# A change to a kernel

A Trainium2 kernel in raw Bass. Each change is traced through the code before it is run; then its result is given, and at the end why.

## The inputs

From the reference program:

~~~python
kernel_name = 'mk_flamingo_gated_d2_seqx_r4_d9bf8c'
~~~

The reference program's inputs, by name, type and shape:

~~~text
x: float32 [8, 512, 256]
ctx_1024: float32 [8, 512, 256]
mask_BxSxS2_ik0: int32 [8, 512, 512]
g_xattn: float32 [2]
g_ffn: float32 [2]
L0_xattn_Wq: float32 [256, 256]
L0_xattn_bq: float32 [256]
L0_xattn_Wk: float32 [256, 256]
L0_xattn_bk: float32 [256]
L0_xattn_Wv: float32 [256, 256]
L0_xattn_bv: float32 [256]
L0_xattn_Wo: float32 [256, 256]
L0_xattn_bo: float32 [256]
L0_ffn_w1: float32 [1024, 256]
L0_ffn_b1: float32 [1024]
L0_ffn_w2: float32 [256, 1024]
L0_ffn_b2: float32 [256]
L1_xattn_Wq: float32 [256, 256]
L1_xattn_bq: float32 [256]
L1_xattn_Wk: float32 [256, 256]
L1_xattn_bk: float32 [256]
L1_xattn_Wv: float32 [256, 256]
L1_xattn_bv: float32 [256]
L1_xattn_qn_scale: float32 [256]
L1_xattn_qn_bias: float32 [256]
L1_xattn_kn_scale: float32 [256]
L1_xattn_kn_bias: float32 [256]
L1_xattn_vn_scale: float32 [256]
L1_xattn_vn_bias: float32 [256]
L1_xattn_Wo: float32 [256, 256]
L1_xattn_bo: float32 [256]
L1_ffn_gate_w: float32 [256, 8]
L1_ffn_gate_b: float32 [8]
L1_ffn_w1: float32 [8, 256, 1024]
L1_ffn_w3: float32 [8, 256, 1024]
L1_ffn_w2: float32 [8, 1024, 256]
~~~

## The kernel

This version passes the check below. Parts that the changes do not touch are left out, as marked.

~~~python
# ... lines 1 to 5 stand in the diff
F32R = mybir.dt.float32r
I32, U32 = mybir.dt.int32, mybir.dt.uint32
ALU, ACT, AX = mybir.AluOpType, mybir.ActivationFunctionType, mybir.AxisListType
P = 128
BATCH, SEQ, D = 8, 512, 256
T = BATCH * SEQ
NT = T // P
TPB = SEQ // P
KC = D // P
H, DH = 16, D // 16
FF = 1024
FC = FF // P
NE, TOPK = 8, 2
BLK = 256
NBLK = T * TOPK // BLK + NE - 1
ROWS = NBLK * BLK
BT = BLK // P
WIDE = D + 2
# ... lines 24 to 26 left out
class Steps:
    def __init__(self, eng, sem):
        self.eng, self.sem, self.base, self.n = eng, sem, 0, 0
    def start(self, base):
        self.base, self.n = base, 0
    def done(self, ins):
        self.n += 1
        ins.then_inc(self.sem, 1)
    def wait(self):
        self.eng.wait_ge(self.sem, self.base + self.n)
def bcast_rows(vector_ap, n):
    return vector_ap.rearrange("(a n) -> a n", a=1).broadcast_to([P, n])
def row(vector_ap):
    return vector_ap.rearrange("(a n) -> a n", a=1)
QK_A, QK_B, FOLD = 6, 5, 4
QK_OWN = DH - QK_A - QK_B
PV_OWN = 7
# ... lines 44 to 50 stand in the diff
        sb = lambda n, s, d=F32: ctx.enter_context(nc.sbuf_tensor("a_" + n, s, d))
        sem = lambda n: ctx.enter_context(nc.semaphore("a_" + n))
        two = lambda n, s, d=F32: [sb(f"{n}{p}", s, d) for p in range(2)]
        wq = sb("wq", [P, KC, D])
        wkv = sb("wkv", [P, KC, 2 * D])
        wo = sb("wo", [P, KC, D])
        bias_row = sb("bias_row", [1, 4 * D])
# ... lines 58 to 63 stand in the diff
        shift = sb("shift", [P, NT])
        cT = two("cT", [P, KC, P])
        xn = two("xn", [P, D])
        xnT = sb("xnT", [P, KC, P])
# ... lines 68 to 96 left out
        ps = ctx.enter_context(nc.psum_tensor("a_ps", [P, 8, 512], F32))
        ps_T, ps_s, ps_q, ps_y = (ps[:, n, 0:D] for n in range(4))
        ps_kv, ps_x, ps_h = (ps[:, n, :] for n in range(4, 7))
        ps_o, ps_e = ps[:, 7, 0:D], ps[:, 7, D:D + PV_OWN * H]
        x_in = [sem(f"x_in{n}") for n in range(3)]
        biases_in, w_in, f_in, g_in, z_out = sem("biases_in"), sem("w_in"), sem("f_in"), sem("g_in"), sem("z_out")
        bias_split, consts, tanh_done = sem("bias_split"), sem("consts"), sem("tanh_done")
        stats_done, rstd_done, shift_done = sem("stats_done"), sem("rstd_done"), sem("shift_done")
        c_in, c_used = [sem(f"c_in{p}") for p in range(2)], sem("c_used")
# ... lines 106 to 120 left out
        heads = lambda a, n: a.rearrange("p (i d j) -> p i d j", i=n, d=DH)
# ... lines 122 to 133 left out
        def wait(eng, semaphore, count):
            if count > 0:
                eng.wait_ge(semaphore, count)
        block = ctx.enter_context(nc.Block())
        @block.sync
        def _(sp):
            xv = x.rearrange("(t p) d -> p t d", p=P)
            k2 = lambda w: w.rearrange("(c p) n -> p c n", p=P)
            cv = ctxT.rearrange("(c p) t -> p c t", p=P)
# ... lines 143 to 150 left out
            for n, b in enumerate((bq, bk, bv, bo)):
                sp.dma_start(bias_row[:, n * D:(n + 1) * D], row(b)).then_inc(biases_in, 16)
            context(0)
            sp.dma_start(wkv[:, :, 0:D], k2(Wk)).then_inc(w_in, 16)
            sp.dma_start(wkv[:, :, D:2 * D], k2(Wv)).then_inc(w_in, 16)
            sp.dma_start(wq[:, :, :], k2(Wq)).then_inc(w_in, 16)
            sp.dma_start(wo[:, :, :], k2(Wo)).then_inc(w_in, 16)
            context(1)
            x_part(1)
            sp.dma_start(w1[:, :, :], k2(w1T)).then_inc(f_in, 16)
            sp.dma_start(w2[:, :, :], k2(w2T)).then_inc(f_in, 16)
            sp.dma_start(b1c[:, :], b1).then_inc(f_in, 16)
            sp.dma_start(b2_row[:, :], row(b2)).then_inc(f_in, 16)
            x_part(2)
            for t in range(2, NT):
                context(t)
                if t == TPB:
                    sp.wait_ge(consts, 7)
                    reps = ROWS // P // PER_ZERO
# ... lines 170 to 176 stand in the diff
            pool.dma_start(gl[:, 2:4], bcast_rows(g_ffn, 2)).then_inc(g_in, 16)
            pool.memset(ident_f[:, :], 0.0).then_inc(consts, 1)
            pool.memset(ones3[:, :], 1.0).then_inc(consts, 1)
            pool.memset(half[:, :], -0.5).then_inc(consts, 1)
            pool.wait_ge(consts, 3)
            pool.affine_select(out=ident_f[:, :], in_=ident_f[:, :], compare_op=ALU.not_equal, fill=1.0,
                               base=0, pattern=[[-1, P]], channel_multiplier=1).then_inc(consts, 1)
            pool.memset(ones_h[:, :], 1.0).then_inc(consts, 1)
            pool.memset(blank[:, :, 0:D + 1], 0.0).then_inc(consts, 1)
            pool.memset(blank[:, :, D + 1:WIDE].bitcast(I32), T).then_inc(consts, 1)
            def x_deviations(n):
                tiles = span(PARTS_OF_X[n])
                pool.wait_ge(stats_done, n + 1)
                pool.tensor_tensor(mu_rs[:, 1, tiles], eps_t[:, tiles], half[:, tiles], ALU.pow).then_inc(rstd_done, 1)
                pool.wait_ge(rstd_done, n + 1)
                pool.tensor_tensor(shift[:, tiles], shift[:, tiles], mu_rs[:, 1, tiles], ALU.mult).then_inc(shift_done, 1)
# ... lines 193 to 407 left out
        def _(dve):
            steps = Steps(dve, chain)
            def x_stats(n):
                tiles = PARTS_OF_X[n]
                dve.wait_ge(x_in[n], 16)
                for t in tiles:
                    steps.done(tile_stats(dve, X, stats, t))
                steps.wait()
                for t in tiles:
                    steps.done(dve.bn_aggr(mu_rs[:, :, t], stats[:, t, :]))
# ... lines 418 to 433 stand in the diff
                                             keys(k_sb[t % 2][:, 0:QK_OWN * H], QK_OWN), ALU.mult))
                steps.wait()
                wait(dve, s_ps, t - 1)
                dve.tensor_reduce(own_s[t % 2][:, :], own_qk[:, :].rearrange("p (n d) -> p n d", d=QK_OWN), AX.X, ALU.add)\
                    .then_inc(own_made, 1)
            def largest(t):
# ... lines 440 to 443 left out
                dve.tensor_tensor(sm[:, :].rearrange("p (i j) -> p i j", i=H), s3, wide(mx), ALU.subtract).then_inc(s_ready, 1)
# ... lines 445 to 462 left out
            def update(t):
                dve.wait_ge(y_ps, t + 1)
                dve.scalar_tensor_tensor(out=X[:, t, :], in0=ps_y, scalar=tg[:, 0:1], in1=X[:, t, :],
                                         op0=ALU.mult, op1=ALU.add).then_inc(y_used, 1)
                dve.wait_ge(y_used, t + 1)
                steps.done(tile_stats(dve, X, stats, t))
            def f_update(t):
                dve.wait_ge(f_out, t + 1)
                dve.tensor_tensor(X[:, t, :], ps_y, X[:, t, :], ALU.add).then_inc(f_used, 1)
                dve.wait_ge(f_used, t + 1)
                tile_stats(dve, X, stats, t)
            def f_layernorm(b):
# ... lines 475 to 478 left out
                steps.done(dve.tensor_scalar(shift[:, pair], mu_rs[:, 0, pair], -1.0, None, ALU.mult))
                dve.tensor_scalar(eps_t[:, pair], mu_rs[:, 1, pair], 1e-5, None, ALU.add).then_inc(f_stats, 1)
            def f_low(b):
                dve.wait_ge(x_high, b + 1)
# ... lines 483 to 489 stand in the diff
                if block_of(t, 4) is not None:
                    f_low(block_of(t, 4))
# ... lines 492 to 505 left out
                if t == -2:
                    x_stats(2)
# ... lines 508 to 513 stand in the diff
    return X[:, t, :]
def col(mu_rs, k, t):
    return mu_rs[:, k, t:t + 1] if isinstance(t, int) else mu_rs[:, k, bass.ds(t, 1)]
# ... lines 517 to 521 left out
def layernorm_stats(dve, steps, stats, mu_rs, var_eps, eps, stats_done, tiles):
# ... lines 523 to 525 left out
    dve.tensor_scalar_add(var_eps[:, span(tiles)], mu_rs[:, 1, span(tiles)], eps).then_inc(stats_done, 1)
# ... lines 527 to 532 left out
PARTS = 6
HROWS = PARTS * DH
MROWS = 2
# ... lines 536 to 551 stand in the diff
    return [n for n in range(NT) if split_of(n) == unit]
def group_at(unit):
    return unit // 4 if unit % 4 == 0 and 0 <= unit < NUNITS else None
def maxima_at(unit):
# ... lines 556 to 562 stand in the diff
def bank_m_events(unit):
    early, late = [], []
    if group_at(unit - 5) is not None:
# ... lines 566 to 568 left out
    if group_at(unit + 2) is not None:
        early.append(("rows", group_at(unit + 2)))
    b, u = divmod(unit, UNITS)
    if 1 <= b <= BATCH and u in (3, 4):
# ... lines 573 to 579 stand in the diff
        sem = lambda n: ctx.enter_context(nc.semaphore("x_" + n))
        two = lambda n, s, d=F32: [sb(f"{n}{p}", s, d) for p in range(2)]
        pair = lambda n: [sem(n + "0"), sem(n + "1")]
        QS = two("QS", [HROWS + MROWS, H, SEQ], BF16)
        KS = two("KS", [HROWS + MROWS, H, SEQ], BF16)
# ... lines 585 to 610 stand in the diff
        mx = two("mx", [P, 4, TPB])
        mp = two("mp", [P, TPB, MROWS, 4], BF16)
        rows = sb("rows", [MROWS * 4, SEQ], BF16)
# ... lines 614 to 616 left out
        OTn = sb("OTn", [P, GROUPS, SEQ])
        ones_k = OTn[:, 0, 0:D].bitcast(BF16)
        cT = lambda n: (parts[1][n - 2][:, 0, :, 0:2 * P].bitcast(F32) if 2 <= n < EARLY else cT_two[n % 2][:, :, :])
# ... lines 620 to 636 stand in the diff
        mq_in, mk_in = sem("mq_in"), sem("mk_in")
        q_masked, k_masked = sem("q_masked"), sem("k_masked")
        kv_ps, kv_var, kv_shift, kv_used = (sem(n) for n in ("kv_ps", "kv_var", "kv_shift", "kv_used"))
        xn_done, xT_ps, xT_sb = sem("xn_done"), sem("xT_ps"), sem("xT_sb")
# ... lines 641 to 647 stand in the diff
        st_ready, exp_done, pv_done, o_sb = sem("st_ready"), sem("exp_done"), sem("pv_done"), sem("o_sb")
        UNITS_RUN = range(FIRST_UNIT, LAST_UNIT)
        m_use, m_freed, m_before = {}, {}, {}
        last = None
        for unit in UNITS_RUN:
# ... lines 653 to 655 left out
                    if e[0] in ("spread", "output"):
                        m_freed[e] = len(m_freed) + 2
# ... lines 658 to 711 stand in the diff
                sp.dma_start(wo[at, :, :], wo4[j // 2, j % 2]).then_inc(wo_in, 16)
                sp.dma_start(v_scale[at, :], v_s[j]).then_inc(wo_in, 16)
                sp.dma_start(v_shift[at, :], v_b[j]).then_inc(wo_in, 16)
            sp.dma_start(o_row, row(bo)).then_inc(wo_in, 16)
            for unit in UNITS_RUN:
                for n in tiles_at(unit + 4):
# ... lines 718 to 734 stand in the diff
                        keep_part(b, 0)
                    if spread_of(b) == unit:
                        keep_part(b, 1)
# ... lines 738 to 763 stand in the diff
                pool.tensor_tensor(mu_rs[:, 1, tiles], var_eps[:, tiles], half[:, tiles], ALU.pow).then_inc(rstd_done, 1)
            def kv_deviations(n):
# ... lines 766 to 769 left out
                pool.tensor_tensor(nm3[p][:, 1:3], nm3[p][:, 1:3], rs3[p][:, 1:3], ALU.mult).then_inc(kv_shift, 1)
            def q_deviations(n):
# ... lines 772 to 775 left out
                pool.tensor_tensor(nm3[p][:, 0:1], nm3[p][:, 0:1], rs3[p][:, 0:1], ALU.mult).then_inc(q_shift, 1)
            def part_at(n, k):
                b, j = divmod(n, TPB)
                return parts[b % 2][k][:, :, :, j * P:(j + 1) * P].rearrange("p k c n -> p (k c) n")
# ... lines 780 to 806 stand in the diff
                    q_deviations(n)
                if unit == FIRST_UNIT + 4:
# ... lines 809 to 812 left out
                for b, j in k_masks:
                    mask_of_k(b, j)
# ... lines 815 to 821 stand in the diff
                    mm = pe.matmul(bank_of(n), cT(n)[:, c, :], wkv[:, c, :], start=(c == 0), stop=False)
                mm.then_inc(c_used, 1)
                pe.matmul(bank_of(n), ones3[:, :], bias3[:, 1:3, :].rearrange("p k n -> p (k n)"), start=False, stop=True).then_inc(kv_ps, 1)
# ... lines 825 to 830 left out
            def project_q(n):
# ... lines 832 to 835 left out
                pe.matmul(out, ones3[:, :], bias3[:, 0, :], start=False, stop=True).then_inc(q_ps, 1)
            def turn_qk(n):
                pe.wait_ge(q_used, n + 1)
                for k in range(2):
                    for c in range(KC):
                        at = 2 * k + c
                        mm = pe.transpose(bank_of(n)[:, at * P:(at + 1) * P], t_qk(n)[:, k, c * P:(c + 1) * P], ident_f[:, :])
                mm.then_inc(turned, 1)
# ... lines 844 to 850 stand in the diff
                          start=True, stop=True).then_inc(s1_ps, 1)
            def scores(unit, k):
                b, u = divmod(unit, UNITS)
                g, kc = divmod(u, TPB)
                e, h = 4 * unit + k, 4 * g + k
                if unit == 0 and k == 0:
                    pe.wait_ge(full_done, EARLY)
                if u == 0 and k == 0:
                    pe.wait_ge(k_masked, TPB * (b + 1))
                if kc == 0 and k == 0:
                    pe.wait_ge(rows_in, 16 * MROWS * (GROUPS * b + g + 1))
# ... lines 862 to 877 left out
            def bank_m(event):
# ... lines 879 to 904 left out
                else:
                    q = n % TPB
                    for g in range(GROUPS):
# ... lines 908 to 923 stand in the diff
                            turn_qk(n)
                    for m in islice(maxima, 1):
# ... lines 926 to 932 left out
                for n in tiles_at(unit):
                    project_kv(n)
# ... lines 935 to 946 stand in the diff
            def copy_xT(n):
                act.wait_ge(xT_ps, n + 1)
                act.activation(xnT(n), bank_of(n)[:, 0:D], ACT.Copy).then_inc(xT_sb, 1)
            def normalise_kv(n):
# ... lines 951 to 954 left out
                if n > EARLY:
                    act.wait_ge(turned, n)
                act.activation(t_qk(n)[:, 1, :], bank_of(n)[:, 0:D], ACT.Identity, bias=nm[:, 1:2], scale=rs[:, 1:2])
                if b > 2:
                    act.wait_ge(pv_done, UNITS * (b - 2))
                act.activation(V[b % 3][:, j, :, 0:DH].rearrange("p (e c) d -> p c e d", c=2), by_head(bank_of(n)[:, D:2 * D]),
                               ACT.Identity, bias=nm[:, 2:3], scale=rs[:, 2:3]).then_inc(kv_used, 1)
# ... lines 962 to 965 left out
            def part_at(n, k):
                b, j = divmod(n, TPB)
# ... lines 968 to 985 stand in the diff
                if k == 0:
                    wait(act, pv_done, unit - 1)
                act.activation(PT[unit % 2][:, k, :], ps_st[e % 3], ACT.Exp, scale=DH ** -0.5).then_inc(exp_done, 1)
            def copy_o(g):
# ... lines 990 to 992 left out
                act.activation(OT[:, :], ps_o, ACT.Copy).then_inc(o_sb, 1)
            def copy_rows(g):
# ... lines 995 to 1009 stand in the diff
                            middle_part(n)
                    if k == 1:
                        for n in tiles_at(unit - 2):
                            copy_xT(n)
                    if k == 2:
# ... lines 1015 to 1021 stand in the diff
                        if group_at(unit + 2) is not None:
                            copy_rows(group_at(unit + 2))
                        if group_at(unit - 4) is not None:
# ... lines 1025 to 1032 stand in the diff
            def split_bias(whole, remainder, part):
                steps.done(dve.tensor_copy(part(0), whole))
                steps.wait()
                steps.done(dve.tensor_tensor(remainder, whole, part(0), ALU.subtract))
                steps.wait()
# ... lines 1038 to 1043 stand in the diff
                                  ALU.subtract, ALU.mult).then_inc(xn_done, 1)
            def kv_stats(n):
                p = n % 4
# ... lines 1047 to 1054 left out
                dve.tensor_scalar(ve3[p][:, 1:3], mv3[p][:, 1:3, 1], 1e-6, None, ALU.add).then_inc(kv_var, 1)
# ... lines 1056 to 1076 left out
            def split_maxima(g):
# ... lines 1078 to 1083 left out
                dve.scalar_tensor_tensor(out=m[:, :, 1, :], in0=largest, scalar=-1.0, in1=m[:, :, 0, :],
                                         op0=ALU.mult, op1=ALU.subtract).then_inc(max_split, 1)
# ... lines 1086 to 1091 left out
            def divide(g):
                use = m_use["spread", g]
                dve.wait_ge(m_ready, use + 1)
                dve.tensor_tensor(OTn[:, g % GROUPS, :], OT[:, :], ps_m, ALU.mult).then_inc(m_free, 1)
            def output(t):
                use = m_use["output", t]
                dve.wait_ge(m_ready, use + 1)
                dve.scalar_tensor_tensor(out=tile_of(X, t), in0=ps_m[:, 0:D], scalar=tg[:, 1:2], in1=tile_of(X, t),
                                         op0=ALU.mult, op1=ALU.add).then_inc(m_free, 1)
# ... lines 1101 to 1108 stand in the diff
                early, late = bank_m_events(unit)
                if group_at(unit + 2) is not None:
                    split_maxima(group_at(unit + 2))
# ... lines 1112 to 1126 left out
                for what, n in late:
                    if what == "sums":
                        invert_sums(n)
                    elif what == "spread":
# ... lines 1131 to 1137 stand in the diff
                    dve.wait_ge(o_bias, 1)
                    steps.done(dve.tensor_tensor(o_row, o_row, ps_m[0:1, 0:D], ALU.add))
# ... lines 1140 to 1142 left out
                    for g in range(GROUPS):
                        dve.tensor_scalar(wo[:, g, :], wo[:, g, :], v_scale[:, g:g + 1], None, ALU.mult).then_inc(wo_scaled, 1)
def experts(nc, M1, X, tg, ident_f, stats, mu_rs, xs, out):
    gate_w, gate_b, w1, w3, w2 = M1
    with ExitStack() as ctx:
        sb = lambda n, s, d=F32: ctx.enter_context(nc.sbuf_tensor("m_" + n, s, d))
        sem = lambda n: ctx.enter_context(nc.semaphore("m_" + n))
        two = lambda n, s, d=F32: [sb(f"{n}{p}", s, d) for p in range(2)]
# ... lines 1151 to 1154 left out
        ps = ctx.enter_context(nc.psum_tensor("m_ps", [P, 8, 512], F32))
# ... lines 1156 to 1161 left out
        hi_done, lo_done = [sem(f"hi_done{n}") for n in range(3)], [sem(f"lo_done{n}") for n in range(3)]
# ... lines 1163 to 1175 left out
        def low_part(eng, j, p, n):
            eng.wait_ge(hi_done[n], j + 1)
            eng.tensor_tensor(w_lo[p][n][:, :, :], raw[n][:, :, :], w_hi[p][n][:, :, :].bitcast(F32), ALU.subtract)\
                .then_inc(lo_done[n], 1)
        rows = out.rearrange("b s d -> (b s) d")
        with ExitStack() as route:
            sb = lambda n, s, d=F32: route.enter_context(nc.sbuf_tensor("r_" + n, s, d))
            sem_ = lambda n: route.enter_context(nc.semaphore("r_" + n))
# ... lines 1184 to 1198 left out
            full = lambda n, d=F32: sb(n, [P, NT, NE], d)
# ... lines 1200 to 1214 left out
            w_in, consts, iotas = sem_("w_in"), sem_("consts"), sem_("iotas")
# ... lines 1216 to 1234 left out
            def _(pool):
# ... lines 1236 to 1241 left out
                pool.affine_select(out=before_b[:, :], in_=ones_b[:, :], compare_op=ALU.is_gt, fill=0.0,
                                   base=0, pattern=[[1, P]], channel_multiplier=-1).then_inc(consts, 1)
# ... lines 1244 to 1384 left out
        with ExitStack() as run:
            sb = lambda n, s, d=F32: run.enter_context(nc.sbuf_tensor("e_" + n, s, d))
            sem_ = lambda n: run.enter_context(nc.semaphore("e_" + n))
            two = lambda n, s, d=F32: [sb(f"{n}{p}", s, d) for p in range(2)]
# ... lines 1389 to 1589 left out
def layers(nc, x, ctxT, mask, maskT, g_xattn, g_ffn, L0, F0, L1, M1, out):
    kept = nc.dram_tensor("parts", (2, 3, 2, H // 2, DH, 2 * SEQ), BF16, kind="Internal").ap()
    xs = nc.dram_tensor("expert_in", (ROWS, WIDE), F32, kind="Internal").ap()
    with ExitStack() as ctx:
        sb = lambda n, s, d=F32: ctx.enter_context(nc.sbuf_tensor(n, s, d))
        X = sb("X", [P, NT, D])
        tg = sb("tanh_g", [P, 4])
# ... lines 1597 to 1604 stand in the diff
    import concourse.bacc as bacc
    from concourse.bass_utils import run_bass_kernel_spmd
    nc = bacc.Bacc("TRN2", target_bir_lowering=False, num_devices=1)
    arrays = {}
    def dram(name, a):
        a = np.ascontiguousarray(a)
        arrays[f"in_{name}_dram"] = a
        return nc.dram_tensor(f"in_{name}_dram", a.shape, mybir.dt.from_np(a.dtype), kind="ExternalInput").ap()
# ... lines 1613 to 1640 left out
~~~

## The check

Each version is built for the chip and then run in the instruction-level simulator with its race detector on. The run must end, and the outputs must be finite and agree with the reference within bounds. A version can fail by a data race, a semaphore race, a deadlock, NaN or inf, wrong values, a read of memory that it has not written, or a refusal by the build. The simulator fills memory that was never written with NaN and refuses most reads of bytes that still belong to an earlier tile. The race detector takes semaphore waits and drains, with what follows from them, as order. Queue order serves between TensorE's matmuls and transposes, except in the row-tile case below; on another engine it does not order a compute instruction's write after an earlier compute instruction's read, whatever the distance. It also counts as data races, when nothing orders them, two engines on one PSUM bank and 32-partition quadrant, reads included; two matmuls from different row tiles of one tiling mode into one bank and quadrant; and two Pool instructions in which different Q7 cores both read or both write the same 16 partitions, the cores being counted from each operand's start partition. A wait on an engine's compute instruction covers its earlier compute instructions. Most reads of SBUF or PSUM bytes last written under another tensor's name are refused, padding included.

## Change 1, to the kernel above

~~~diff
--- before.py
+++ after.py
@@ -1,5 +1,6 @@
 import concourse.bass as bass
 from concourse import mybir
+from collections import namedtuple
 from contextlib import ExitStack
 from itertools import islice
 F32, BF16, F16, F8 = mybir.dt.float32, mybir.dt.bfloat16, mybir.dt.float16, mybir.dt.float8e4
@@ -44,7 +45,8 @@
 PV_POOL = H - PV_OWN
 PAIR = 2 * P
 NPAIR = FC // 2
-def first_layer(nc, x, ctxT, g_xattn, g_ffn, W, F0, X, tg, ident_f, stats, mu_rs, xs_dram):
+Ahead = namedtuple("Ahead", "wq wkv cT scale4 shift4 mask_q mask_k bias3 loaded bias3_in")
+def first_layer(nc, x, ctxT, mask, maskT, g_xattn, g_ffn, W, F0, L1, X, tg, ident_f, stats, mu_rs, xs_dram, ahead):
     Wq, bq, Wk, bk, Wv, bv, Wo, bo = W
     w1T, b1, w2T, b2 = F0
     with ExitStack() as ctx:
@@ -58,6 +60,8 @@
         bias_rest = sb("bias_rest", [1, 4 * D])
         bias_parts = sb("bias_parts", [1, 3, 4 * D], BF16)
         bias3 = sb("bias3", [3, 4 * D], BF16)
+        next_row, next_rest = sb("next_row", [1, 3 * D]), sb("next_rest", [1, 3 * D])
+        next_parts = sb("next_parts", [1, 3, 3 * D], BF16)
         ones3 = sb("ones3", [3, P], BF16)
         eps_t = sb("eps", [P, NT])
         half = sb("half", [P, NT])
@@ -170,7 +174,24 @@
                     sp.dma_start(xs_dram.rearrange("(p r) d -> p (r d)", p=P).rearrange("p (k n) -> p k n", k=reps),
                                  blank[:, :, :].rearrange("p r d -> p (r d)").unsqueeze(1)
                                  .broadcast_to([P, reps, PER_ZERO * WIDE])).then_inc(z_out, 16)
+                if t == TPB + 1:
+                    for n, b in enumerate((L1[1], L1[3], L1[5])):
+                        sp.dma_start(next_row[:, n * D:(n + 1) * D], row(b)).then_inc(biases_in, 16)
+            for n in range(2):
+                sp.dma_start(ahead.cT[n][:, :, :], cv[:, :, n * P:(n + 1) * P]).then_inc(ahead.loaded, 16)
+            sp.dma_start(ahead.wkv[:, :, 0:D], k2(L1[2])).then_inc(ahead.loaded, 16)
+            sp.dma_start(ahead.wkv[:, :, D:2 * D], k2(L1[4])).then_inc(ahead.loaded, 16)
+            sp.dma_start(ahead.wq[:, :, :], k2(L1[0])).then_inc(ahead.loaded, 16)
+            sp.dma_start(ahead.scale4[:, :], L1[6]).then_inc(ahead.loaded, 16)
+            sp.dma_start(ahead.shift4[:, :], L1[7]).then_inc(ahead.loaded, 16)
+            sp.dma_start(ahead.mask_q[:, :], mask[0, 0:P, :]).then_inc(ahead.loaded, 16)
+            sp.dma_start(ahead.mask_k[:, :], maskT[0, 0:P, :]).then_inc(ahead.loaded, 16)
+            sp.wait_ge(bias_split, 2)
+            for n in range(3):
+                sp.dma_start(ahead.bias3[n:n + 1, :, :].rearrange("p k n -> p (k n)"), next_parts[:, n, :]).then_inc(ahead.bias3_in, 16)
             sp.wait_ge(z_out, 16)
+            sp.wait_ge(ahead.loaded, AHEAD)
+            sp.wait_ge(ahead.bias3_in, 3 * 16)
         @block.gpsimd
         def _(pool):
             pool.dma_start(gl[:, 0:2], bcast_rows(g_xattn, 2)).then_inc(g_in, 16)
@@ -418,16 +439,16 @@
                 steps.wait()
                 steps.done(dve.tensor_scalar(shift[:, span(tiles)], mu_rs[:, 0, span(tiles)], -1.0, None, ALU.mult))
                 dve.tensor_scalar(eps_t[:, span(tiles)], mu_rs[:, 1, span(tiles)], 1e-5, None, ALU.add).then_inc(stats_done, 1)
-            def split_biases():
-                dve.wait_ge(biases_in, 4 * 16)
-                part = lambda n: bias_parts[:, n, :]
-                steps.done(dve.tensor_copy(part(0), bias_row[:, :]))
-                steps.wait()
-                steps.done(dve.tensor_tensor(bias_rest[:, :], bias_row[:, :], part(0), ALU.subtract))
-                steps.wait()
-                steps.done(dve.tensor_copy(part(1), bias_rest[:, :]))
-                steps.wait()
-                dve.tensor_tensor(part(2), bias_rest[:, :], part(1), ALU.subtract).then_inc(bias_split, 1)
+            def split_biases(n_in, whole, remainder, parts):
+                dve.wait_ge(biases_in, n_in * 16)
+                part = lambda n: parts[:, n, :]
+                steps.done(dve.tensor_copy(part(0), whole[:, :]))
+                steps.wait()
+                steps.done(dve.tensor_tensor(remainder[:, :], whole[:, :], part(0), ALU.subtract))
+                steps.wait()
+                steps.done(dve.tensor_copy(part(1), remainder[:, :]))
+                steps.wait()
+                dve.tensor_tensor(part(2), remainder[:, :], part(1), ALU.subtract).then_inc(bias_split, 1)
             def own_scores(t):
                 dve.wait_ge(q_copied, t + 1)
                 steps.done(dve.tensor_tensor(own_qk[:, :].rearrange("p (i j d) -> p d i j", i=H, j=H), queries(ps_q[:, 0:QK_OWN * H], QK_OWN),
@@ -483,7 +504,7 @@
                 dve.tensor_tensor(x_lo[:, :, :].rearrange("p c n -> p (c n)"), ps_x,
                                   x_hi[:, :, :].bitcast(F32).rearrange("p c n -> p (c n)"), ALU.subtract).then_inc(x_low, 1)
             x_stats(0)
-            split_biases()
+            split_biases(4, bias_row, bias_rest, bias_parts)
             x_stats(1)
             dve.wait_ge(tanh_done, 1)
             for t in ROUNDS:
@@ -508,6 +529,8 @@
                 if t == -1:
                     dve.wait_ge(w1_high, 1)
                     dve.tensor_tensor(w1_lo[:, :, :], w1[:, :, :], w1_hi[:, :, :].bitcast(F32), ALU.subtract).then_inc(w1_low, 1)
+                if t == NT + 1:
+                    split_biases(7, next_row, next_rest, next_parts)
                 if within(t - 6):
                     f_update(t - 6)
 def tile_of(X, t):
@@ -536,16 +559,17 @@
 GROUPS = H // 4
 VW = DH + 1
 UNITS = GROUPS * TPB
+AHEAD = 9 * 16
 NUNITS = BATCH * UNITS
 EARLY = TPB
 Q_PARTS, K_PARTS = (0, 0, 1, 1, 0, 2), (0, 1, 0, 1, 2, 0)
-FIRST_UNIT, LAST_UNIT = -18, NUNITS + 5
+FIRST_UNIT, LAST_UNIT = -22, NUNITS + 5
 def start_of(n):
-    return FIRST_UNIT if n < EARLY else 4 * n - 30
+    return FIRST_UNIT if n < EARLY else 4 * n - 34 if n < EARLY + 3 else 4 * n - 30
 def split_of(n):
-    return FIRST_UNIT + 4 + n if n < EARLY else start_of(n) + 4
+    return start_of(n) + 4
 def spread_of(b):
-    return split_of(TPB * b + TPB - 1) + 3
+    return split_of(TPB * b + TPB - 1) + (3 if b else 1)
 def tiles_at(unit):
     return [n for n in range(NT) if start_of(n) == unit]
 def splits_at(unit):
@@ -556,7 +580,7 @@
     first = 4 * (unit + 6)
     return [m for m in range(first, first + 4) if 0 <= m < BATCH * H * TPB]
 def masks_at(unit):
-    q_at = lambda b, j: max(FIRST_UNIT, UNITS * (b - 1) - 6 + 4 * j)
+    q_at = lambda b, j: max(FIRST_UNIT + 3, UNITS * (b - 1) - 6 + 4 * j)
     k_at = lambda b, j: UNITS * (b - 1) + 4 * j
     every = [(b, j) for b in range(BATCH) for j in range(TPB)]
     return [e for e in every if q_at(*e) == unit], [e for e in every if k_at(*e) == unit]
@@ -573,7 +597,7 @@
         early.append(("output", TPB * (b - 1) + 2 * (u - 3)))
         late.append(("output", TPB * (b - 1) + 2 * (u - 3) + 1))
     return early, late
-def cross_attention(nc, ctxT, mask, maskT, L1, X, tg, ident_f, stats, mu_rs, kept):
+def cross_attention(nc, ctxT, mask, maskT, L1, X, tg, ident_f, stats, mu_rs, kept, ahead):
     Wq, bq, Wk, bk, Wv, bv, qk_s, qk_b, v_s, v_b, Wo, bo = L1
     with ExitStack() as ctx:
         sb = lambda n, s, d=F32: ctx.enter_context(nc.sbuf_tensor("x_" + n, s, d))
@@ -585,26 +609,22 @@
         V = [sb(f"V{p}", [P, TPB, H, VW]) for p in range(3)]
         bias_q = two("bias_q", [P, TPB, SEQ], BF16)
         bias_k = two("bias_k", [P, TPB, SEQ], BF16)
-        mask_q, mask_k = sb("mask_q", [P, SEQ], I32), sb("mask_k", [P, SEQ], I32)
-        wq = sb("wq", [P, KC, D])
-        wkv = sb("wkv", [P, KC, 2 * D])
+        mask_q, mask_k, wq, wkv, cT_two, bias3 = ahead.mask_q, ahead.mask_k, ahead.wq, ahead.wkv, ahead.cT, ahead.bias3
+        scale4, shift4 = ahead.scale4, ahead.shift4
         wo = sb("wo", [P, GROUPS, D])
-        bias3 = sb("bias3", [3, 3, D], BF16)
         bias3_o = sb("bias3_o", [3, D], BF16)
         ones3 = sb("ones3", [3, P], BF16)
         ident_b = sb("ident_b", [P, P], BF16)
         pick = sb("pick", [P, 4])
-        scale4, shift4 = sb("scale4", [P, 4]), sb("shift4", [P, 4])
         v_scale, v_shift = sb("v_scale", [P, GROUPS]), sb("v_shift", [P, GROUPS])
         var_eps, half = sb("eps", [P, NT]), sb("half", [P, NT])
-        cT_two = two("cT", [P, KC, P])
         x_one, t_one = sb("xn", [P, D]), sb("t", [P, 2, D])
         stats3 = [sb(f"stats3{p}", [P, 3, 6]) for p in range(4)]
         mv3 = [sb(f"mv3{p}", [P, 3, 2]) for p in range(4)]
         ve3 = [sb(f"ve3{p}", [P, 3]) for p in range(4)]
         rs3 = [sb(f"rs3{p}", [P, 3]) for p in range(4)]
         nm3 = [sb(f"nm3{p}", [P, 3]) for p in range(4)]
-        full, rest = sb("full", [P, 4, P]), sb("rest", [P, 4, P])
+        full_one, rest_one = sb("full", [P, 4, P]), sb("rest", [P, 4, P])
         parts = [[sb(f"part{k}{p}", [P, 2, 2, SEQ], BF16) for k in range(3)] for p in range(2)]
         PT = two("PT", [P, 4, SEQ])
         dump = sb("dump", [P, SEQ], BF16)
@@ -620,17 +640,16 @@
         xn = lambda n: PT[1][:, n, D:2 * D] if n < EARLY else x_one[:, :]
         xnT = lambda n: PT[1][:, n, 0:D] if n < EARLY else x_one[:, :]
         t_qk = lambda n: PT[0][:, n, :].rearrange("p (k d) -> p k d", k=2) if n < EARLY else t_one[:, :, :]
-        bias_row, bias_rest = QS[1][0:1, 0:3, :].bitcast(F32), QS[1][0:1, 3:6, :].bitcast(F32)
-        bias_part = lambda n: QS[1][0:1, 6 + 3 * n:9 + 3 * n, 0:D]
+        full = lambda n: PT[1][:, n, :].rearrange("p (k n) -> p k n", k=4) if n < EARLY else full_one[:, :, :]
+        rest = lambda n: PT[0][:, n, :].rearrange("p (k n) -> p k n", k=4) if n < EARLY else rest_one[:, :, :]
         o_row, o_rest = KS[1][0:1, 0, :].bitcast(F32), KS[1][0:1, 1, :].bitcast(F32)
         o_part = lambda n: KS[1][0:1, 2 + n, 0:D]
         ps = ctx.enter_context(nc.psum_tensor("x_ps", [P, 8, 512], F32))
         ps_st = [ps[:, n, :] for n in range(3)]
         ps_o, ps_m, ps_max, ps_p = ps[:, 3, :], ps[:, 4, :], [ps[:, 5, :], ps[:, 6, :]], ps[:, 7, :]
         bank_of = lambda n: ps_st[n - 1] if 0 < n < EARLY else ps_p
-        biases_in, bias_split, bias3_in = sem("biases_in"), sem("bias_split"), sem("bias3_in")
-        o_bias = sem("o_bias")
-        w_in, wo_in = sem("w_in"), sem("wo_in")
+        bias_split, bias3_in = sem("bias_split"), sem("bias3_in")
+        o_bias, wo_in = sem("o_bias"), sem("wo_in")
         consts, consts_v, wo_scaled = (sem(n) for n in ("consts", "consts_v", "wo_scaled"))
         chain, pool_chain, stats_done, rstd_done = sem("chain"), sem("pool_chain"), sem("stats_done"), sem("rstd_done")
         c_in, c_used = pair("c_in"), sem("c_used")
@@ -641,7 +660,7 @@
         q_ps, q_var, q_shift, q_used = (sem(n) for n in ("q_ps", "q_var", "q_shift", "q_used"))
         turned, full_done, hi_done, rest_done, mid_done, lo_done = (sem(n) for n in (
             "turned", "full_done", "hi_done", "rest_done", "mid_done", "lo_done"))
-        spread_in, hi_out, rest_out = sem("spread_in"), sem("hi_out"), sem("rest_out")
+        first_in, spread_in, hi_out, rest_out = sem("first_in"), sem("spread_in"), sem("hi_out"), sem("rest_out")
         s1_ps, s1_used = sem("s1_ps"), sem("s1_used")
         max_split, rows_sb, rows_in = sem("max_split"), sem("rows_sb"), sem("rows_in")
         m_ready, m_free, inverted = sem("m_ready"), sem("m_free"), sem("inverted")
@@ -658,54 +677,40 @@
         def wait(eng, semaphore, count):
             if count > 0:
                 eng.wait_ge(semaphore, count)
+        CONSTS = 12
         block = ctx.enter_context(nc.Block())
         @block.sync
         def _(sp):
             k2 = lambda w: w.rearrange("(c p) n -> p c n", p=P)
             cv = ctxT.rearrange("(c p) t -> p c t", p=P)
             def context(n):
-                wait(sp, c_used, n - 1 if n >= EARLY + 2 else n - 3)
+                wait(sp, c_used, n - 1 if n >= EARLY else 0)
                 sp.dma_start(cT(n), cv[:, :, n * P:(n + 1) * P]).then_inc(c_in[n % 2], 16)
             def load_mask_q(b, j):
-                wait(sp, q_masked, TPB * b + j)
+                sp.wait_ge(q_masked, TPB * b + j)
                 sp.dma_start(mask_q[:, :], mask[b, j * P:(j + 1) * P, :]).then_inc(mq_in, 16)
             def load_mask_k(b, j):
-                wait(sp, k_masked, TPB * b + j)
+                sp.wait_ge(k_masked, TPB * b + j)
                 sp.dma_start(mask_k[:, :], maskT[b, j * P:(j + 1) * P, :]).then_inc(mk_in, 16)
             def keep_part(b, part):
                 sp.wait_ge((hi_done, mid_done, lo_done)[part], TPB * (b + 1))
                 wait(sp, spread_in, 16 * 2 * PARTS * (b - 1))
                 sp.dma_start(kept[b % 2, part].rearrange("k e d n -> (e d) k n"),
                              parts[b % 2][part][:, :, :, :].rearrange("p k c n -> p k (c n)")).then_inc(rest_out if part else hi_out, 16)
-            def spread_part(b, part):
+            def spread_part(b, part, pairs, landed):
                 sp.wait_ge(*((rest_out, 32 * (b + 1)) if part else (hi_out, 16 * (b + 1))))
                 for k, (stack, order) in enumerate(((QS, Q_PARTS), (KS, K_PARTS))):
                     for slot in range(PARTS):
                         if order[slot] == part:
-                            sp.dma_start(stack[b % 2][slot * DH:(slot + 1) * DH, :, :].rearrange("d (e c) n -> d e (c n)", c=2),
-                                         kept[b % 2, part, k].rearrange("e d n -> d e n")).then_inc(spread_in, 16)
-            def place_rows(g):
-                b = g // GROUPS
-                sp.wait_ge(rows_sb, g + 1)
-                heads = slice(4 * (g % GROUPS), 4 * (g % GROUPS) + 4)
-                for r in range(MROWS):
-                    sp.dma_start(QS[b % 2][HROWS + r:HROWS + r + 1, heads, :], rows[4 * r:4 * r + 4, :]).then_inc(rows_in, 16)
-            for n, v in enumerate((bq, bk, bv)):
-                sp.dma_start(bias_row[:, n, :], row(v)).then_inc(biases_in, 16)
-            for n in range(EARLY):
+                            to = stack[b % 2][slot * DH:(slot + 1) * DH, :, :].rearrange("d (e c) n -> d e (c n)", c=2)
+                            sp.dma_start(to[:, pairs, :], kept[b % 2, part, k].rearrange("e d n -> d e n")[:, pairs, :]).then_inc(landed, 16)
+            for n in range(2, EARLY):
                 context(n)
-            sp.dma_start(wkv[:, :, 0:D], k2(Wk)).then_inc(w_in, 16)
-            sp.dma_start(wkv[:, :, D:2 * D], k2(Wv)).then_inc(w_in, 16)
-            sp.dma_start(wq[:, :, :], k2(Wq)).then_inc(w_in, 16)
-            sp.dma_start(scale4[:, :], qk_s).then_inc(w_in, 16)
-            sp.dma_start(shift4[:, :], qk_b).then_inc(w_in, 16)
-            load_mask_q(0, 0)
-            load_mask_k(0, 0)
             sp.wait_ge(consts_v, 2)
             for p in range(2):
                 sp.dma_start(KS[p][HROWS:HROWS + MROWS, :, :],
                              ones_k[HROWS:HROWS + MROWS, :].unsqueeze(1).broadcast_to([MROWS, H, SEQ])).then_inc(wo_in, 16)
-            sp.wait_ge(consts, 3)
+            sp.wait_ge(consts, CONSTS)
             wo4 = Wo.rearrange("(c g k d) n -> k c d g n", c=2, k=2, d=DH)
             for j in range(4):
                 at = slice(32 * j, 32 * j + DH)
@@ -718,17 +723,14 @@
                     if n >= EARLY:
                         context(n)
                 q_masks, k_masks = masks_at(unit + 2)
-                if unit == FIRST_UNIT:
-                    load_mask_q(0, 1)
                 for b, j in q_masks:
-                    load_mask_q(b, j)
+                    if b or j:
+                        load_mask_q(b, j)
                 for b, j in k_masks:
                     if b or j:
                         load_mask_k(b, j)
-                if group_at(unit + 2) is not None:
-                    place_rows(group_at(unit + 2))
                 if unit == -6:
-                    sp.wait_ge(bias_split, 2)
+                    sp.wait_ge(bias_split, 1)
                     sp.dma_start(bias3_o[:, :], KS[1][0:1, 2:5, 0:D]).then_inc(bias3_in, 16)
                 for b in range(BATCH):
                     if spread_of(b) == unit + 1:
@@ -738,26 +740,31 @@
                         keep_part(b, 2)
                         wait(sp, st_ready, UNITS * 4 * (b - 1))
                         if b == 1:
-                            sp.wait_ge(bias3_in, 4 * 16)
+                            sp.wait_ge(bias3_in, 16)
                         for part in range(3):
-                            spread_part(b, part)
+                            spread_part(b, part, slice(0, 2) if b == 0 else slice(0, H // 2), spread_in if b else first_in)
+                        if b == 0:
+                            for part in range(3):
+                                spread_part(0, part, slice(2, H // 2), spread_in)
         @block.gpsimd
         def _(pool):
             steps = Steps(pool, pool_chain)
-            pool.memset(wo[:, :, :], 0.0).then_inc(consts, 1)
-            pool.memset(v_scale[:, :], 0.0).then_inc(consts, 1)
-            pool.memset(v_shift[:, :], 0.0).then_inc(consts, 1)
+            pool.memset(ones3[:, :], 1.0).then_inc(consts, 1)
             pool.memset(half[:, :], -0.5).then_inc(consts, 1)
-            pool.memset(ones3[:, :], 1.0).then_inc(consts, 1)
-            pool.memset(ident_b[:, :], 0.0).then_inc(consts, 1)
-            pool.memset(pick[:, :], 0.0).then_inc(consts, 1)
-            for p in range(3):
-                pool.memset(V[p][:, :, :, DH:VW], 1.0).then_inc(consts, 1)
-            pool.wait_ge(consts, 7)
-            pool.affine_select(out=ident_b[:, :], in_=ident_b[:, :], compare_op=ALU.not_equal, fill=1.0,
-                               base=0, pattern=[[-1, P]], channel_multiplier=1).then_inc(consts, 1)
-            pool.affine_select(out=pick[:, :], in_=pick[:, :], compare_op=ALU.not_equal, fill=1.0,
-                               base=-DH, pattern=[[-32, 4]], channel_multiplier=1).then_inc(consts, 1)
+            pool.wait_ge(consts, 2)
+            def constants():
+                pool.memset(ident_b[:, :], 0.0).then_inc(consts, 1)
+                pool.memset(pick[:, :], 0.0).then_inc(consts, 1)
+                pool.memset(v_scale[:, :], 0.0).then_inc(consts, 1)
+                pool.memset(v_shift[:, :], 0.0).then_inc(consts, 1)
+                pool.memset(wo[:, :, :], 0.0).then_inc(consts, 1)
+                for p in range(3):
+                    pool.memset(V[p][:, :, :, DH:VW], 1.0).then_inc(consts, 1)
+                pool.wait_ge(consts, 4)
+                pool.affine_select(out=ident_b[:, :], in_=ident_b[:, :], compare_op=ALU.not_equal, fill=1.0,
+                                   base=0, pattern=[[-1, P]], channel_multiplier=1).then_inc(consts, 1)
+                pool.affine_select(out=pick[:, :], in_=pick[:, :], compare_op=ALU.not_equal, fill=1.0,
+                                   base=-DH, pattern=[[-32, 4]], channel_multiplier=1).then_inc(consts, 1)
             def x_deviations(n):
                 tiles = span((FIRST, OTHERS)[n])
                 pool.wait_ge(stats_done, n + 1)
@@ -780,27 +787,30 @@
             def remainder(n):
                 pool.wait_ge(hi_done, n + 1)
                 wait(pool, lo_done, n)
-                pool.tensor_tensor(rest[:, :, :], full[:, :, :], part_at(n, 0), ALU.subtract).then_inc(rest_done, 1)
+                pool.tensor_tensor(rest(n), full(n), part_at(n, 0), ALU.subtract).then_inc(rest_done, 1)
             def low_part(n):
                 pool.wait_ge(mid_done, n + 1)
                 wait(pool, spread_in, 16 * 2 * PARTS * (n // TPB - 1))
-                pool.tensor_tensor(part_at(n, 2), rest[:, :, :], part_at(n, 1), ALU.subtract).then_inc(lo_done, 1)
+                pool.tensor_tensor(part_at(n, 2), rest(n), part_at(n, 1), ALU.subtract).then_inc(lo_done, 1)
             def mask_of_q(b, j):
                 n = TPB * b + j
-                pool.wait_ge(mq_in, 16 * (n + 1))
+                pool.wait_ge(*((mq_in, 16 * n) if n else (ahead.loaded, AHEAD)))
                 wait(pool, s1_used, H * TPB * (b - 1))
                 pool.tensor_scalar(bias_q[b % 2][:, j, :], mask_q[:, :], 0.0, NEG, ALU.is_equal, ALU.mult).then_inc(q_masked, 1)
             def mask_of_k(b, j):
                 n = TPB * b + j
-                pool.wait_ge(mk_in, 16 * (n + 1))
+                pool.wait_ge(*((mk_in, 16 * n) if n else (ahead.loaded, AHEAD)))
                 wait(pool, st_ready, UNITS * 4 * (b - 1))
                 pool.tensor_scalar(bias_k[b % 2][:, j, :], mask_k[:, :], 0.0, NEG, ALU.is_equal, ALU.mult).then_inc(k_masked, 1)
             x_deviations(0)
+            constants()
             for unit in UNITS_RUN:
                 for n in splits_at(unit - 2):
-                    low_part(n)
+                    if n >= EARLY:
+                        low_part(n)
                 for n in splits_at(unit - 1):
-                    remainder(n)
+                    if n >= EARLY:
+                        remainder(n)
                 for n in tiles_at(unit - 1):
                     kv_deviations(n)
                 for n in tiles_at(unit - 3):
@@ -815,7 +825,7 @@
         @block.tensor
         def _(pe):
             def project_kv(n):
-                pe.wait_ge(c_in[n % 2], 16 * max(2, n // 2 + 1))
+                wait(pe, c_in[n % 2], 16 * (n // 2))
                 if n >= EARLY:
                     pe.wait_ge(full_done, n if n > EARLY else 1)
                 for c in range(KC):
@@ -844,7 +854,9 @@
             def scores_for_maximum(m):
                 b, i = divmod(m, H * TPB)
                 h, q = divmod(i, TPB)
-                if i == 0:
+                if m == 0:
+                    pe.wait_ge(first_in, 16 * 2 * PARTS)
+                elif i == 0 or m == 16:
                     pe.wait_ge(spread_in, 16 * 2 * PARTS * (b + 1))
                 wait(pe, s1_used, m - 1)
                 pe.matmul(ps_max[m % 2], QS[b % 2][0:HROWS, h, q * P:(q + 1) * P], KS[b % 2][0:HROWS, h, :],
@@ -908,16 +920,16 @@
                         pe.matmul(ps_m[:, 0:D], OTn[:, g, q * P:(q + 1) * P], wo[:, g, :], start=(g == 0), stop=False)
                     mm = pe.matmul(ps_m[:, 0:D], ones3[:, :], bias3_o[:, :], start=False, stop=True)
                 mm.then_inc(m_ready, 1)
-            pe.wait_ge(w_in, 5 * 16)
-            pe.wait_ge(bias3_in, 3 * 16)
-            pe.wait_ge(consts, 12)
+            pe.wait_ge(ahead.loaded, AHEAD)
+            pe.wait_ge(ahead.bias3_in, 3 * 16)
+            pe.wait_ge(consts, 1)
             for unit in UNITS_RUN:
                 maxima = iter(maxima_at(unit))
                 early, late = bank_m_events(unit)
                 for k in range(4):
                     if 0 <= unit < NUNITS:
                         scores(unit, k)
-                    if k == 1:
+                    if k == (1 if unit >= 0 else 0):
                         for n in tiles_at(unit - 2):
                             turn_x(n)
                         for n in tiles_at(unit - 4):
@@ -935,12 +947,13 @@
                 for e in late:
                     bank_m(e)
                 if unit == -8:
+                    pe.wait_ge(consts, CONSTS)
                     pe.wait_ge(wo_in, 15 * 16)
                     for g in range(GROUPS):
                         mm = pe.matmul(ps_m[0:1, 0:D], v_shift[:, g:g + 1], wo[:, g, :], start=(g == 0), stop=(g == GROUPS - 1))
                     mm.then_inc(o_bias, 1)
                 if unit == 0:
-                    pe.wait_ge(bias3_in, 4 * 16)
+                    pe.wait_ge(bias3_in, 16)
                     pe.wait_ge(wo_scaled, GROUPS)
         @block.scalar
         def _(act):
@@ -968,18 +981,19 @@
                 return parts[b % 2][k][:, :, :, j * P:(j + 1) * P].rearrange("p k c n -> p (k c) n")
             def scale_and_shift(n):
                 act.wait_ge(turned, n + 1)
-                wait(act, rest_done, n)
+                if n > EARLY:
+                    act.wait_ge(rest_done, n)
                 for k in range(4):
-                    a = act.activation(full[:, k, :], bank_of(n)[:, k * P:(k + 1) * P], ACT.Identity,
+                    a = act.activation(full(n)[:, k, :], bank_of(n)[:, k * P:(k + 1) * P], ACT.Identity,
                                        bias=shift4[:, k:k + 1], scale=scale4[:, k:k + 1])
                 a.then_inc(full_done, 1)
             def high_part(n):
                 act.wait_ge(full_done, n + 1)
                 wait(act, spread_in, 16 * 2 * PARTS * (n // TPB - 1))
-                act.activation(part_at(n, 0), full[:, :, :], ACT.Copy).then_inc(hi_done, 1)
+                act.activation(part_at(n, 0), full(n), ACT.Copy).then_inc(hi_done, 1)
             def middle_part(n):
                 act.wait_ge(rest_done, n + 1)
-                act.activation(part_at(n, 1), rest[:, :, :], ACT.Copy).then_inc(mid_done, 1)
+                act.activation(part_at(n, 1), rest(n), ACT.Copy).then_inc(mid_done, 1)
             def exp(unit, k):
                 e = 4 * unit + k
                 act.wait_ge(st_ready, e + 1)
@@ -995,15 +1009,20 @@
                 act.wait_ge(m_ready, m_use["rows", g] + 1)
                 wait(act, rows_in, 16 * MROWS * g)
                 act.activation(rows[:, :], ps_m.bitcast(BF16)[0:MROWS * 4, 0:SEQ], ACT.Copy).then_inc(rows_sb, 1)
-            act.wait_ge(bias_split, 1)
-            for n in range(3):
-                act.dma_start(bias3[n:n + 1, :, :], bias_part(n)).then_inc(bias3_in, 16)
-            act.wait_ge(w_in, 5 * 16)
+            def place_rows(g):
+                b = g // GROUPS
+                act.wait_ge(rows_sb, g + 1)
+                heads = slice(4 * (g % GROUPS), 4 * (g % GROUPS) + 4)
+                for r in range(MROWS):
+                    act.dma_start(QS[b % 2][HROWS + r:HROWS + r + 1, heads, :], rows[4 * r:4 * r + 4, :]).then_inc(rows_in, 16)
+            act.wait_ge(ahead.loaded, AHEAD)
             for unit in UNITS_RUN:
                 for k in range(4):
                     if 0 <= unit < NUNITS:
                         exp(unit, k)
                     if k == 0:
+                        if group_at(unit + 1) is not None:
+                            place_rows(group_at(unit + 1))
                         for n in splits_at(unit - 1):
                             high_part(n)
                         for n in splits_at(unit - 2):
@@ -1015,7 +1034,8 @@
                         for n in tiles_at(unit - 3):
                             normalise_q(n)
                         for n in splits_at(unit):
-                            scale_and_shift(n)
+                            if n >= EARLY:
+                                scale_and_shift(n)
                     if k == 3:
                         for n in tiles_at(unit - 1):
                             normalise_kv(n)
@@ -1025,8 +1045,6 @@
                             copy_o(group_at(unit - 4))
         @block.vector
         def _(dve):
-            dve.memset(ps_o, 0.0).then_inc(consts_v, 1)
-            dve.memset(ones_k[HROWS:HROWS + MROWS, :], 1.0).then_inc(consts_v, 1)
             steps = Steps(dve, chain)
             def x_stats(n):
                 layernorm_stats(dve, steps, stats, mu_rs, var_eps, 1e-5, stats_done, (FIRST, OTHERS)[n])
@@ -1038,6 +1056,20 @@
                 steps.done(dve.tensor_copy(part(1), remainder))
                 steps.wait()
                 dve.tensor_tensor(part(2), remainder, part(1), ALU.subtract).then_inc(bias_split, 1)
+            def part_at(n, k):
+                return parts[0][k][:, :, :, n * P:(n + 1) * P].rearrange("p k c n -> p (k c) n")
+            def scale_and_shift(n):
+                dve.wait_ge(turned, n + 1)
+                for k in range(4):
+                    d = dve.tensor_scalar(full(n)[:, k, :], bank_of(n)[:, k * P:(k + 1) * P], scale4[:, k:k + 1], shift4[:, k:k + 1],
+                                          ALU.mult, ALU.add)
+                d.then_inc(full_done, 1)
+            def remainder(n):
+                dve.wait_ge(hi_done, n + 1)
+                dve.tensor_tensor(rest(n), full(n), part_at(n, 0), ALU.subtract).then_inc(rest_done, 1)
+            def low_part(n):
+                dve.wait_ge(mid_done, n + 1)
+                dve.tensor_tensor(part_at(n, 2), rest(n), part_at(n, 1), ALU.subtract).then_inc(lo_done, 1)
             def normalise(n):
                 wait(dve, q_ps, n if n > EARLY else 0)
                 dve.tensor_scalar(xn(n), tile_of(X, n), col(mu_rs, 0, n), col(mu_rs, 1, n),
@@ -1101,8 +1133,8 @@
                 dve.wait_ge(m_free, m_freed["output", t])
                 tile_stats(dve, X, stats, t)
             x_stats(0)
-            dve.wait_ge(biases_in, 3 * 16)
-            split_bias(bias_row, bias_rest, bias_part)
+            dve.memset(ps_o, 0.0).then_inc(consts_v, 1)
+            dve.memset(ones_k[HROWS:HROWS + MROWS, :], 1.0).then_inc(consts_v, 1)
             dve.wait_ge(rstd_done, 1)
             for unit in UNITS_RUN:
                 maxima = iter(maxima_at(unit))
@@ -1131,7 +1163,17 @@
                         divide(n)
                     elif what == "output":
                         output(n)
-                if unit == FIRST_UNIT + 3:
+                if unit == FIRST_UNIT + 4:
+                    dve.wait_ge(ahead.loaded, AHEAD)
+                    for n in range(EARLY):
+                        scale_and_shift(n)
+                        if n > 1:
+                            remainder(n - 2)
+                    for n in range(EARLY - 2, EARLY):
+                        remainder(n)
+                        low_part(n - 2)
+                    for n in range(EARLY - 2, EARLY):
+                        low_part(n)
                     x_stats(1)
                     dve.wait_ge(rstd_done, 2)
                 if unit == -8:
@@ -1597,8 +1639,12 @@
         ident_f = sb("ident_f", [P, P])
         stats = sb("stats", [P, NT, 6])
         mu_rs = sb("mu_rs", [P, 2, NT])
-        first_layer(nc, x, ctxT, g_xattn, g_ffn, L0, F0, X, tg, ident_f, stats, mu_rs, xs)
-        cross_attention(nc, ctxT, mask, maskT, L1, X, tg, ident_f, stats, mu_rs, kept)
+        ahead = Ahead(sb("next_wq", [P, KC, D]), sb("next_wkv", [P, KC, 2 * D]), [sb(f"next_cT{p}", [P, KC, P]) for p in range(2)],
+                      sb("next_scale", [P, 4]), sb("next_shift", [P, 4]), sb("next_mask_q", [P, SEQ], I32),
+                      sb("next_mask_k", [P, SEQ], I32), sb("next_bias3", [3, 3, D], BF16),
+                      ctx.enter_context(nc.semaphore("next_loaded")), ctx.enter_context(nc.semaphore("next_bias3_in")))
+        first_layer(nc, x, ctxT, mask, maskT, g_xattn, g_ffn, L0, F0, L1, X, tg, ident_f, stats, mu_rs, xs, ahead)
+        cross_attention(nc, ctxT, mask, maskT, L1, X, tg, ident_f, stats, mu_rs, kept, ahead)
         experts(nc, M1, X, tg, ident_f, stats, mu_rs, xs, out)
 def kernel(**inputs):
     import numpy as np
~~~

### Trace

1. Inventory, in the order of the diff.
 - Header: `namedtuple`, `Ahead`, a longer `first_layer` signature.
 - First layer buffers: `next_row`, `next_rest`, `next_parts`.
 - First layer SP: three bias DMAs on `biases_in`, nine DMAs on `ahead.loaded`, three on `ahead.bias3_in`, waits at the end.
 - First layer DVE: `split_biases` takes parameters; a second call at `t == NT + 1`.
 - Schedule: `AHEAD`, `FIRST_UNIT = -22`, `start_of`, `split_of`, `spread_of`, mask units.
 - Cross attention buffers: moved into `ahead`; `full(n)` and `rest(n)` lie in `PT[1]`, `PT[0]` for early tiles.
 - Semaphores: `first_in` is new; `biases_in` and `w_in` go; `CONSTS = 12`.
 - SP: `context`, mask loads, split spread; `place_rows` moves to ACT.
 - Pool: constants reordered; early remainder and low parts leave Pool.
 - PE: new initial waits, `c_in` counts, first-maximum wait, early transposes at `k == 0`.
 - ACT: early `scale_and_shift` leaves ACT.
 - DVE: early `scale_and_shift`, `remainder`, `low_part` enter one block at `FIRST_UNIT + 4`, before `x_stats(1)`.
 - `layers`: allocates `ahead` and passes it.

2. First-layer counts. `ahead.loaded` gets two `cT`, two `wkv`, one `wq`, scale, shift and two masks: 9 × 16 = 144 = `AHEAD`. `ahead.bias3_in` gets 48. The second bias split waits for 7 × 16, and four plus three bias DMAs exist. `L1[1], L1[3], L1[5]` are bq, bk, bv; each DMA into `bias3` is one row of 768 bf16 values on both sides. `f_update(t - 6)` makes the rounds reach past NT + 1, so `sp.wait_ge(bias_split, 2)` is met. These counts close.

3. Space. The cross-attention tensors moved to `ahead` keep their sizes. The first layer and the experts grow, but their lists are partly left out, so no total can be formed.

4. Constants. Pool increments: `ones3`, `half` (2), then `ident_b`, `pick`, `v_scale`, `v_shift`, `wo`, three V (10), two `affine_select` (12). `pool.wait_ge(consts, 4)` covers `ident_b` and `pick`. PE waits 12 at unit -8, before the first maxima at unit -6. SP waits 12 before writing `wo`. Closed.

5. Context loads. `cT(2)` and `cT(3)` raise `c_in[0]` and `c_in[1]` to 16. PE waits `16 * (n // 2)`: 0, 0, 16, 16, 32. Tile 4 overwrites `cT_two[0]` after `c_used >= 3`. Closed.

6. Split spread. `Q_PARTS` and `K_PARTS` give 12 DMAs per spread, so `first_in` and `spread_in` each reach 192 for batch 0. Maxima 0 to 15 use heads 0 to 3, that is pairs 0 and 1, which `slice(0, 2)` covers. Maximum 16 comes at unit -2 and waits for `spread_in`. Closed.

7. New schedule by hand. EARLY = 4. `start_of(0..3)` = -22. `start_of(4)` = 16 - 34 = -18, `start_of(5)` = -14, `start_of(6)` = -10, `start_of(7)` = -2. `split_of(0..3)` = -18, all four in one unit, where the old code had -14, -13, -12, -11. Tile 4 thus starts in the same unit in which DVE runs its new block, `unit == FIRST_UNIT + 4` = -18.

8. DVE's block at unit -18, in program order: scale 0, scale 1, scale 2, remainder 0, scale 3, remainder 1, remainder 2, `low_part(0)`, remainder 3, `low_part(1)`, then `low_part(2)`, `low_part(3)`, `x_stats(1)`. The scales need `turned`; PE runs `turn_qk(0..3)` at unit -18, `k == 0`. The remainders need `hi_done`, which ACT raises at unit -17, `k == 0`, through `splits_at(unit - 1)`. ACT reaches that point: in unit -18 it has no tile at -19, -20 or -21, and its `scale_and_shift` is skipped by `if n >= EARLY`. So DVE gets as far as `low_part(0)`.

9. Can `low_part(0)` start? It begins with `dve.wait_ge(mid_done, n + 1)`, so `mid_done >= 1`. The only increment is ACT's `middle_part`, under `for n in splits_at(unit - 2)` at `k == 0`. With the split at -18, that is ACT unit -16. ACT must first finish unit -17.

10. What does ACT do in the rest of unit -17? At `k == 1`, tiles_at(-19) is empty. At `k == 2`, tiles_at(-20) and splits_at(-17) are empty. At `k == 3`: `for n in tiles_at(unit - 1): normalise_kv(n)`, and tiles_at(-18) = [4]. So `normalise_kv(4)` stands before `middle_part(0)` on ACT. ACT's queue is strict FIFO by the Trainium skill's TensorE page, and its sequencer cannot pass a wait.

11. What does `normalise_kv(4)` need? Its activation uses `bias=nm[:, 1:2], scale=rs[:, 1:2]`, the values Pool makes in `kv_deviations(4)`, announced by `kv_shift`. The wait lines of `normalise_kv` are left out, but this is a true data dependence of the passing code. Pool's `kv_deviations(4)` runs at Pool unit -17 and needs the variance from DVE's `kv_stats(4)`, which ends in `.then_inc(kv_var, 1)`.

12. Where is `kv_stats(4)` on DVE? Its call is in left-out lines, so both positions are tested.
 - In a unit after -18: it stands behind the block, hence behind `low_part(0)`. The cycle is DVE `low_part(0)` → ACT `middle_part(0)` → ACT `normalise_kv(4)` → Pool `kv_deviations(4)` → DVE `kv_stats(4)` → DVE `low_part(0)`.
 - In unit -18 before the block: it needs the PSUM output of `project_kv(4)`, which waits `pe.wait_ge(full_done, n if n > EARLY else 1)`, so `full_done >= 1`. That increment now comes only from DVE's `scale_and_shift(0)` in the block behind it. That too is a cycle.
 The code printed after the block in the same unit is only the unit -8 work, so no third position in unit -18 helps.

13. Could the old order have hidden this? There, Pool did `low_part(n)` two units after the split and ACT did the scaling, so DVE never waited on `mid_done`. The new block places DVE's wait for ACT unit -16 in DVE unit -18, with tile 4's statistics needed by ACT unit -17 in between. The suspicion follows to failure.

14. SP and the rest. SP unit -18 `keep_part(0, 0)` waits `hi_done >= 4`; scale 3 has run by then, so ACT meets it. SP unit -17 waits on `mid_done` in `keep_part(0, 1)` and joins the hang. Pool's mask for (0, 0) at unit -19 needs only `ahead.loaded`; it closes. The moved `place_rows` waits for `rows_sb` from ACT's own `copy_rows` one unit earlier; it closes.

15. Weighing. No data race or wrong value is found ahead of unit -18. The cycle depends on program order and counts alone, so it occurs on every schedule and for either placement of `kv_stats(4)`. The forecast is a hang early in cross attention, with DVE waiting on `mid_done` or `kv_ps`.

Verdict before the run: it deadlocks (chance of passing: 5 in 100).

### Result

The version deadlocked.

~~~text
DeadlockException: Deadlock detected!
simulate(): machine quiescent with 37 timeline(s) still parked — deadlock:
  core 0 I-11056: parked on SemWait { wait: SyncWait { sync_type: semaphore, id: 179, ant_name: Some("x_kv_shift"), wait_mode: sem_ge_imm, wait_value: Some(5), wait_reg: None }, receive_overhead_ns: 8 }
  core 0 I-13152: parked on SemWait { wait: SyncWait { sync_type: semaphore, id: 192, ant_name: Some("x_mid_done"), wait_mode: sem_ge_imm, wait_value: Some(1), wait_reg: None }, receive_overhead_ns: 7 }
[cut]
~~~

## Trying a fix

Steps 8 to 12 found the fault. `x_kv_shift` >= 5 fits ACT in `normalise_kv(4)` at unit -17; `x_mid_done` >= 1 is DVE's `low_part(0)`, so `kv_stats(4)` stands behind the block. The remaining list is cut. ACT must run the early middle parts before `normalise_kv(4)`.

~~~diff
--- before.py
+++ after.py
@@ -1026,6 +1026,10 @@
                         for n in splits_at(unit - 1):
                             high_part(n)
+                        for n in splits_at(unit - 1):
+                            if n < EARLY:
+                                middle_part(n)
                         for n in splits_at(unit - 2):
-                            middle_part(n)
+                            if n >= EARLY:
+                                middle_part(n)
                     if k == 1:
                         for n in tiles_at(unit - 2):
~~~

At unit -17, `k == 0`, ACT now runs four high parts and then four middle parts. High part 3 needs only scale 3, which stands behind remainder 0; middle parts 0 and 1 need remainders 0 and 1, which stand before `low_part(0)`. DVE leaves the block and reaches `kv_stats(4)`. Counts and space are unchanged. The main risk is a left-out position of `normalise(4)` relative to `x_stats(1)`, or a race that the hang hid. Chance of passing: 77 in 100.

The patched version passed the check.

The check passed, so the message's cycle is gone and nothing that the hang hid fails there; the patched version was not run on a chip. It cures the fault: the early middle parts still wait for `rest_done`, only one unit sooner. It keeps the whole change; ACT now holds its later work of unit -17 until remainder 3 is done. Another place to mend, not run here, is DVE's block, with the early low parts moved behind `kv_stats(4)`.

## Why change 1 failed

The deciding rule, that the ACT and DVE queues are strict FIFO, comes from the Trainium skill's TensorE page: an instruction behind an unmet wait cannot serve the engine that would meet it. Before the change Pool made the early low parts, so DVE had no wait on ACT's middle parts and could go on to the next tile's statistics. A chip would hang too, by the same counts (not run).

The trace in hindsight. The forecast of the trace was right, and by the reported cause. Steps 8 to 11 decided it.

Steps 11 and 12 rested on left-out lines, the wait in `normalise_kv` and the place of `kv_stats(4)`. The message confirms the wait for `x_kv_shift` at 5. The wait for `x_mid_done` at 1 shows that DVE got as far as `low_part(0)`, and the pass of the patched version rules out the placement before the block, since that cycle would survive the patch. So the `kv_ps` alternative of step 15 falls away. The pass also clears, under the check, the space total that step 3 left open.

To carry over. When a change moves part of a multi-engine chain into one block on an in-order queue, list each wait in the block with the unit of its producer, and check that neither the producer nor anything ahead of it on its queue needs work behind that wait, directly or through other engines.
